# A change to a kernel

A Trainium2 kernel in raw Bass. Each change is traced through the code before it is run; then its result is given, and at the end why.

## The inputs

From the reference program:

~~~python
kernel_name = 'mk_adaln_d1_jaxref_r8_7d505d'
~~~

The reference program's inputs, by name, type and shape:

~~~text
L0_attn_X: float32 [16, 512, 128]
L0_attn_W_in: float32 [772, 128]
L0_attn_conv_w: float32 [512, 4]
L0_attn_conv_b: float32 [512]
L0_attn_dt_bias: float32 [4]
L0_attn_A_log: float32 [4]
L0_attn_D: float32 [4]
L0_attn_norm_w: float32 [256]
L0_attn_W_out: float32 [128, 256]
L0_ffn_Wg: float32 [8, 128]
L0_ffn_W1: float32 [8, 256, 128]
L0_ffn_b1: float32 [8, 256]
L0_ffn_W2: float32 [8, 256, 128]
L0_ffn_b2: float32 [8, 256]
L0_ffn_W3: float32 [8, 128, 256]
L0_ffn_b3: float32 [8, 128]
L0_c: float32 [16, 128]
L0_wmod: float32 [128, 768]
~~~

## The kernel

This version passes the check below. Parts that the changes do not touch are left out, as marked.

~~~python
from contextlib import ExitStack
import concourse.bass as bass
from concourse import mybir
ALU = mybir.AluOpType
ACT = mybir.ActivationFunctionType
F32 = mybir.dt.float32
F32R = mybir.dt.float32r
U32 = mybir.dt.uint32
P = 128
B = 16
L = 512
C = L // P
D = 128
DI = 256
NH = 4
HD = DI // NH
NCT = 4
KC = 4
E = 8
FT = 2
U = E * FT
EPS = 1e-5
SA, CA, GA, SB, CB, GB = range(6)
def program(nc, d):
    ctx = ExitStack()
    with ctx:
        def sb(name, shape, dt=F32):
            return ctx.enter_context(nc.sbuf_tensor(name, shape, dt))
        def bank(name):
            return ctx.enter_context(nc.psum_tensor(name, [P, 512], F32))
        def sem(name):
            return ctx.enter_context(nc.semaphore(name))
        ident = sb("ident", [P, P])
        upto = sb("upto", [P, P])
        upto_r = sb("upto_r", [P, P], F32R)
# ... lines 36 to 41 stand in the diff
        win_hi = sb("win_hi", [P, 772], F32R)
        win_lo = sb("win_lo", [P, 772], F32R)
        w12 = sb("w12", [P, 2 * U * P])
        w12_hi = sb("w12_hi", [P, 2 * U * P], F32R)
        w12_lo = sb("w12_lo", [P, 2 * U * P], F32R)
        w3 = sb("w3", [P, U, D])
        wout = sb("wout", [P, 2, D])
        woutn = sb("woutn", [P, 2, D])
        wg = sb("wg", [P, E])
        cols = sb("cols", [P, NCT * (KC + 1) + 2 * U + 2])
        rows = sb("rows", [P, NH * 3 * C + DI])
        b3 = sb("b3", [E, D])
        wmod = sb("wmod", [P, 6, D])
# ... lines 55 to 57 left out
        nega = sb("nega", [P, C * NH])
        conv_w = cols[:, 0:NCT * KC]
        conv_b = cols[:, NCT * KC:NCT * (KC + 1)]
        b12 = cols[:, NCT * (KC + 1):NCT * (KC + 1) + 2 * U]
        norm_w = cols[:, NCT * (KC + 1) + 2 * U:]
        dt_bias = rows[:, 0:C * NH]
# ... lines 64 to 70 stand in the diff
        rstd = sb("rstd", [P, C])
        xn = sb("xn", [P, C, D])
        h = sb("h", [P, L])
        h_hi = sb("h_hi", [P, L], F32R)
        h_lo = sb("h_lo", [P, L], F32R)
        ccol = sb("ccol", [P, P])
        gabs = sb("gabs", [P, 2 * D])
        gsign = sb("gsign", [P, 2 * D])
        gate = sb("gate", [P, 2, 2 * D])
        wo = sb("wo", [P, 2, D])
        sp = [sb(f"sp{i}", [P, C * NH]) for i in range(10)]
        dt = sb("dt", [P, C * NH])
        da = sb("da", [P, C * NH])
        da_hi = sb("da_hi", [P, C * NH], F32R)
        da_lo = sb("da_lo", [P, C * NH], F32R)
        mda_hi = sb("mda_hi", [P, 2, NH, P], F32R)
        mda_lo = sb("mda_lo", [P, 2, NH, P], F32R)
        decay = sb("decay", [P, C, NH, P])
        edge = sb("edge", [P, C, 2, NH])
        xbc = sb("xbc", [P, NCT, L])
        zs = sb("zs", [P, C, DI])
        tok = sb("tok", [P, C, DI + P])
# ... lines 93 to 99 left out
        ysum = sb("ysum", [P, C, DI])
        y = sb("y", [P, C, DI])
        ss = sb("ss", [P, C])
# ... lines 103 to 105 left out
        x1 = sb("x1", [P, 2, C, D])
        h2 = sb("h2", [P, L])
        h2_hi = sb("h2_hi", [P, 2, L], F32R)
        h2_lo = sb("h2_lo", [P, 2, L], F32R)
        logit = sb("logit", [P, C, E])
        top = sb("top", [P, C, E])
        topi = sb("topi", [P, C, E], U32)
        topf = sb("topf", [P, C, 2])
        gap = sb("gap", [P, C])
        tanh = sb("tanh", [P, C])
        wtop = sb("wtop", [P, C, 2])
        pick = sb("pick", [P, C, E])
# ... lines 118 to 126 stand in the diff
        po = bank("po")
        consts_in, win_in, w12_in, w3_in = sem("consts_in"), sem("win_in"), sem("w12_in"), sem("w3_in")
        s_vec, s_act = sem("setup_vector_step"), sem("setup_scalar_step")
        s_cs, s_mod, s_modt = sem("silu_c_ready"), sem("mod_psum"), sem("mod_ready")
        w12_ready = sem("w12_split")
# ... lines 132 to 138 stand in the diff
        var1, rstd1, xn1, ht_psum = sem("var1"), sem("rstd1"), sem("xn1"), sem("ht_psum")
        h_ready, hhi_ready, hlo_ready = sem("h_ready"), sem("hhi_ready"), sem("hlo_ready")
        dt_psum, dt_taken = sem("dt_psum"), sem("dt_taken")
        sp_neg, sp_exp, sp_w, sp_ln, da_ready = sem("sp_neg"), sem("sp_exp"), sem("sp_w"), sem("sp_ln"), sem("da_ready")
        in_psum, tap0, tapped, silued = sem("in_psum"), sem("tap0"), sem("tapped"), sem("silued")
        z_psum, z_ready = sem("z_psum"), sem("z_ready")
        mda_ready, seg_psum, decayed = sem("mda_ready"), sem("seg_psum"), sem("decayed")
        edge_psum, edge_ready = sem("edge_psum"), sem("edge_ready")
        g_psum, gm_ready, mixed = sem("g_psum"), sem("gm_ready"), sem("mixed")
        tok_psum, tok_ready = sem("tok_psum"), sem("tok_ready")
        xdt_ready, xdecay_ready, xskip_ready = sem("xdt_ready"), sem("xdecay_ready"), sem("xskip_ready")
        snew_psum, state_ready = sem("snew_psum"), sem("state_ready")
        y_psum, y_taken, y_ready, sq_ready = sem("y_psum"), sem("y_taken"), sem("y_ready"), sem("sq_ready")
        yt_psum, yt_ready, out_psum = sem("yt_psum"), sem("yt_ready"), sem("out_psum")
        ms_ready, rstdy_ready, x1_ready = sem("ms_ready"), sem("rstdy_ready"), sem("x1_ready")
        var2, rstd2, xn2, h2t_psum = sem("var2"), sem("rstd2"), sem("xn2"), sem("h2t_psum")
        h2_ready, h2hi_ready, h2lo_ready = sem("h2_ready"), sem("h2hi_ready"), sem("h2lo_ready")
        route_psum, gap_ready, tanh_ready = sem("route_psum"), sem("gap_ready"), sem("tanh_ready")
        comb_ready, combt_psum, combt_ready, b3_psum = sem("comb_ready"), sem("combt_psum"), sem("combt_ready"), sem("b3_psum")
        eg_psum, ev_psum, sg_ready, hid_ready = sem("eg_psum"), sem("ev_psum"), sem("sg_ready"), sem("hid_ready")
        o_psum, acc_ready = sem("o_psum"), sem("acc_ready")
        gated_ready, xo_ready = sem("gated_ready"), sem("xo_ready")
        def wait(eng, s, b, per, n=0):
            v = b * per + n
            if not isinstance(v, int) or v > 0:
                eng.wait_ge(s, v)
        def wide(ap, n):
            return ap.unsqueeze(2).to_broadcast([P, ap.shape[1], n])
# ... lines 167 to 170 left out
                for k in range(2):
                    steps(2 * j + 2 + k, k, 2 * j + 1 + k)
            steps(None, B % 2, B - 1)
# ... lines 174 to 180 stand in the diff
            sp_.dma_start(wmod[:, :, :], d["wmod"]).then_inc(consts_in, 16)
            xv = d["x"].rearrange("b (c p) m -> b p c m", p=P)
            ov = d["out"].rearrange("b (c p) m -> b p c m", p=P)
            sp_.dma_start(x[:, 0, :, :], xv[0]).then_inc(x_in, 16)
            sp_.wait_ge(x_in, 16)
            sp_.dma_start(x[:, 1, :, :], xv[1]).then_inc(x_in, 16)
            def steps(b, par, q):
                if b is not None and not (isinstance(b, int) and b < 2):
                    sp_.wait_ge(x1_ready, b - 1)
                    sp_.wait_ge(x_in, b * 16)
                    sp_.dma_start(x[:, par, :, :], xv[b]).then_inc(x_in, 16)
                if q is not None:
                    wait(sp_, x_out, q, 16)
                    wait(sp_, xo_ready, q, 1, 1)
                    sp_.dma_start(ov[q], xo[:, 1 - par, :, :]).then_inc(x_out, 16)
            run(sp_, steps)
            sp_.wait_ge(x_out, 16 * B)
        @block.gpsimd
        def _(pool):
# ... lines 200 to 236 stand in the diff
                            wait(pool, tok_ready, b, C, c + 1)
                            wait(pool, decayed, b, C, c + 1)
                            xt = tok[:, c, 0:DI].rearrange("p (h d) -> p h d", h=NH)
                            nc.gpsimd.tensor_tensor(out=xdt[:, c, :].rearrange("p (h d) -> p h d", h=NH), in0=xt,
                                                    in1=wide(dt[:, c * NH:(c + 1) * NH], HD), op=ALU.mult).then_inc(xdt_ready, 1)
                            if c < C - 1:
                                wait(pool, xdt_ready, b, C, c + 1)
                                nc.gpsimd.tensor_tensor(out=xdecay[:, c, :].rearrange("p (h d) -> p h d", h=NH),
                                                        in0=xdt[:, c, :].rearrange("p (h d) -> p h d", h=NH),
                                                        in1=wide(decay[:, c, :, P - 1], HD), op=ALU.mult).then_inc(xdecay_ready, 1)
                            nc.gpsimd.tensor_tensor(out=xskip[:, c, :], in0=tok[:, c, 0:DI], in1=d_row,
                                                    op=ALU.mult).then_inc(xskip_ready, 1)
                        if u == 13:
                            power(rstdy, ms, ms_ready, b, rstdy_ready)
                        if u == 14:
                            power(rstd, var, var2, b, rstd2)
                        if u == 15:
# ... lines 254 to 260 stand in the diff
                    nc.gpsimd.tensor_tensor(out=xo[:, p2, :, :], in0=acc[:, p2, :, :],
                                            in1=gate[:, p2, D:2 * D].unsqueeze(1).to_broadcast([P, C, D]),
                                            op=ALU.mult).then_inc(gated_ready, 1)
                    wait(pool, gated_ready, q, 1, 1)
                    nc.gpsimd.tensor_tensor(out=xo[:, p2, :, :], in0=xo[:, p2, :, :], in1=x1[:, p2, :, :],
                                            op=ALU.add).then_inc(xo_ready, 1)
# ... lines 267 to 273 stand in the diff
                nc.scalar.activation(mod[:, r, :], m0[:, r * B:(r + 1) * B], ACT.Copy)
            for r in (CA, CB):
                last = nc.scalar.activation(mod[:, r, :], m0[:, r * B:(r + 1) * B], ACT.Copy, bias=1.0)
            last.then_inc(s_modt, 1)
            nc.scalar.activation(sp[9][:, :], a_log, ACT.Exp).then_inc(s_act, 1)
            act.wait_ge(s_modt, 1)
            act.wait_ge(s_act, 1)
            def steps(b, par, q):
# ... lines 282 to 286 left out
                def conv_first(i):
                    wait(act, in_psum, b, NCT, i + 1)
                    nc.scalar.activation(xbc[:, i, :], (m0, m1)[i % 2][:, :], ACT.Identity, bias=conv_b[:, i:i + 1],
                                         scale=conv_w[:, i * KC + KC - 1:i * KC + KC]).then_inc(tap0, 1)
                def conv_silu(i):
                    wait(act, tapped, b, NCT, i + 1)
                    nc.scalar.activation(xbc[:, i, :], xbc[:, i, :], ACT.Silu).then_inc(silued, 1)
                def z_silu(k):
# ... lines 295 to 307 stand in the diff
                    if u == 1:
                        wait(act, ht_psum, b, 1, 1)
                        for dst, s in ((h, h_ready), (h_hi, hhi_ready)):
# ... lines 311 to 319 stand in the diff
                        conv_first(1)
                        z_silu(0)
                    if u == 4:
                        conv_first(2)
                        conv_silu(0)
                        z_silu(1)
                    if u == 5:
                        conv_first(3)
# ... lines 328 to 365 stand in the diff
            vec.wait_ge(win_in, 16)
# ... lines 367 to 373 stand in the diff
            for k in range(2):
                nc.vector.tensor_scalar(woutn[:, k, :], wout[:, k, :], norm_w[:, k:k + 1], None, ALU.mult)
            vec.wait_ge(s_act, 1)
            nc.vector.tensor_scalar(nega[:, :], sp[9][:, :], -1.0, None, ALU.mult).then_inc(const_ready, 1)
            vec.wait_ge(const_ready, 1)
            STEPS = 37
            def steps(b, par, q):
                count = [0]
                def link(ins):
# ... lines 383 to 389 stand in the diff
                    nc.vector.tensor_copy(touch[:, 0:1], stats[:, 0, 0:1])
                    for c in range(C):
# ... lines 392 to 398 stand in the diff
                        last = nc.vector.tensor_scalar(xn[:, c, :], src[:, c, :], mv[:, c, 0:1], rstd[:, c:c + 1],
                                                       ALU.subtract, ALU.mult)
                    last.then_inc(done, 1)
                def conv_taps(i):
                    wait(vec, tap0, b, NCT, i + 1)
                    for k in range(1, KC):
                        w = conv_w[:, i * KC + KC - 1 - k:i * KC + KC - k]
                        last = nc.vector.scalar_tensor_tensor(out=xbc[:, i, k:L], in0=(m0, m1)[i % 2][:, 0:L - k], scalar=w,
                                                              in1=xbc[:, i, k:L], op0=ALU.mult, op1=ALU.add)
                        if k < KC - 1:
                            link(last)
                    last.then_inc(tapped, 1)
                def y_chunk(c):
                    wait(vec, y_psum, b, C, c + 1)
                    wait(vec, xskip_ready, b, C, c + 1)
                    if c == 0:
                        nc.vector.tensor_tensor(out=ysum[:, c, :], in0=m2[:, 0:DI], in1=xskip[:, c, :],
                                                op=ALU.add).then_inc(y_taken, 1)
                        wait(vec, y_taken, b, C, c + 1)
                    else:
# ... lines 419 to 421 left out
                        nc.vector.tensor_tensor(out=ysum[:, c, :], in0=m2[:, 0:DI], in1=ysum[:, c, :],
                                                op=ALU.add).then_inc(y_taken, 1)
                        wait(vec, y_taken, b, C, c + 1)
                        link(nc.vector.tensor_tensor(out=ysum[:, c, :], in0=ysum[:, c, :], in1=xskip[:, c, :], op=ALU.add))
                    wait(vec, z_ready, b, 2, c // 2 + 1)
                    nc.vector.tensor_tensor(out=y[:, c, :], in0=ysum[:, c, :], in1=zs[:, c, :],
                                            op=ALU.mult).then_inc(y_ready, 1)
                def hidden(u):
                    e, f = u // FT, u % FT
                    wait(vec, sg_ready, q, U, u + 1)
                    wait(vec, ev_psum, q, U, u + 1)
                    if f == 0 and e >= 2:
# ... lines 434 to 463 stand in the diff
                                                       op0=ALU.add, op1=ALU.mult).then_inc(gate_taken, 1)
                        wait(vec, gate_taken, b, 1, 1)
                        link(nc.vector.tensor_scalar(gabs[:, :], gabs[:, :], 0.25, None, ALU.max))
                        wait(vec, xo_ready, b, 1, -1)
                        link(nc.vector.scalar_tensor_tensor(out=gate[:, par, :], in0=gsign[:, :], scalar=-1.0, in1=gabs[:, :],
                                                            op0=ALU.add, op1=ALU.mult))
                        nc.vector.tensor_tensor(out=wo[:, :, :], in0=woutn[:, :, :],
                                                in1=gate[:, par, 0:D].unsqueeze(1).to_broadcast([P, 2, D]),
                                                op=ALU.mult).then_inc(wo_ready, 1)
                        norm_end(x[:, par, :, :], rstd1, xn1)
                    if u == 2:
                        wait(vec, dt_psum, b, 1, 1)
                        nc.vector.tensor_tensor(out=sp[0][:, :], in0=m1[:, 0:C * NH], in1=dt_bias, op=ALU.add).then_inc(dt_taken, 1)
# ... lines 477 to 485 stand in the diff
                        link(nc.vector.reciprocal(sp[6][:, :], sp[5][:, :]))
                        nc.vector.tensor_scalar(sp[7][:, :], sp[3][:, :], 1.0, None, ALU.is_equal)
                        wait(vec, sp_ln, b, 1, 1)
                        link(nc.vector.tensor_tensor(out=sp[8][:, :], in0=sp[4][:, :], in1=sp[6][:, :], op=ALU.mult))
                        link(nc.vector.tensor_tensor(out=sp[5][:, :], in0=sp[8][:, :], in1=sp[7][:, :], op=ALU.add))
                        link(nc.vector.tensor_tensor(out=sp[6][:, :], in0=sp[5][:, :], in1=sp[2][:, :], op=ALU.mult))
                        link(nc.vector.scalar_tensor_tensor(out=dt[:, :], in0=sp[0][:, :], scalar=0.0, in1=sp[6][:, :],
                                                            op0=ALU.max, op1=ALU.add))
                        link(nc.vector.tensor_tensor(out=da[:, :], in0=dt[:, :], in1=nega[:, :], op=ALU.mult))
# ... lines 495 to 502 stand in the diff
                                                in1=upto[:, :].unsqueeze(1).to_broadcast([P, C, P]),
                                                op=ALU.mult).then_inc(gm_ready, 1)
                        wait(vec, gm_ready, b, 1, 1)
                    if 8 <= u < 8 + C:
                        c = u - 8
                        wait(vec, decayed, b, C, c + 1)
                        nc.vector.tensor_tensor(out=mix[:, c, :, :], in0=decay[:, c, :, :],
                                                in1=gm[:, c, :].unsqueeze(1).to_broadcast([P, NH, P]),
                                                op=ALU.mult).then_inc(mixed, 1)
                    if 9 <= u < 8 + C:
                        c = u - 9
                        if c == 0:
                            wait(vec, snew_psum, b, C - 1, c + 1)
                            nc.vector.tensor_copy(state[:, 0, :], m1[:, 0:DI]).then_inc(state_ready, 1)
                        else:
# ... lines 518 to 522 left out
                            nc.vector.tensor_tensor(out=state[:, c, :], in0=m1[:, 0:DI], in1=faded[:, c, :],
                                                    op=ALU.add).then_inc(state_ready, 1)
                    if 9 <= u < 9 + C:
                        y_chunk(u - 9)
                    if u == 13:
                        wait(vec, sq_ready, b, C, C)
                        nc.vector.tensor_scalar(ms[:, :], ss[:, :], 1.0 / DI, EPS, ALU.mult, ALU.add).then_inc(ms_ready, 1)
                    if u == 14:
                        wait(vec, rstdy_ready, b, 1, 1)
                        wait(vec, out_psum, b, 1, 1)
                        wait(vec, xo_ready, b, 1, -1)
                        for c in range(C):
                            last = nc.vector.scalar_tensor_tensor(out=x1[:, par, c, :], in0=m1[:, c * D:(c + 1) * D],
                                                                  scalar=rstdy[:, c:c + 1], in1=x[:, par, c, :],
# ... lines 537 to 546 stand in the diff
                    nc.vector.tensor_copy(touch[:, 1:2], logit[:, 0, 0:1])
                    for c in range(C):
# ... lines 549 to 555 left out
                    wait(vec, tanh_ready, b, 1, 1)
# ... lines 557 to 565 left out
                    nc.vector.tensor_tensor(out=comb[:, par, :, :], in0=comb[:, par, :, :], in1=pick[:, :, :],
                                            op=ALU.add).then_inc(comb_ready, 1)
                    assert count[0] == STEPS, count[0]
                    if isinstance(b, int) and b == 0:
                        vec.wait_ge(w12_in, 16)
                        nc.vector.tensor_copy(w12_hi[:, :], w12[:, :]).then_inc(w12_ready, 1)
# ... lines 572 to 576 left out
        def _(pe):
# ... lines 578 to 587 left out
            def steps(b, par, q):
# ... lines 589 to 605 left out
                def segments(c):
                    wait(pe, mda_ready, b, C, c + 1)
                    if c == 0:
                        wait(pe, z_ready, b, 2, 2)
                    elif c == 1:
                        wait(pe, tapped, b, NCT, 3)
                    else:
                        wait(pe, decayed, b, C, c - 1)
                    o = (m2, m0)[c % 2][:, :]
                    nc.tensor.matmul(o, after_r[:, :], mda_lo[:, c % 2, :, :].rearrange("p h t -> p (h t)"), start=True, stop=False)
                    nc.tensor.matmul(o, after_r[:, :], mda_hi[:, c % 2, :, :].rearrange("p h t -> p (h t)"), start=False,
                                     stop=True).then_inc(seg_psum, 1)
                def to_tokens(c):
# ... lines 619 to 628 stand in the diff
                    if c == 0:
                        wait(pe, gm_ready, b, 1, 1)
                    else:
                        wait(pe, state_ready, b, C - 1, c)
                    nc.tensor.matmul(m1[:, 0:DI], tok[:, c, DI:DI + P], xdecay[:, c, :], start=True, stop=True).then_inc(snew_psum, 1)
# ... lines 634 to 640 stand in the diff
                                                start=True, stop=True)
                    if c > 0:
                        wait(pe, state_ready, b, C - 1, c)
                        last = nc.tensor.matmul(m2[:, DI:2 * DI], xbc[:, 3, c * P:(c + 1) * P], state[:, c - 1, :],
                                                start=True, stop=True)
                    last.then_inc(y_psum, 1)
                def turn_y(c):
                    wait(pe, y_ready, b, C, c + 1)
                    wait(pe, tok_ready, b, C, C)
                    if c > 0:
                        wait(pe, yt_ready, b, C, c)
# ... lines 652 to 654 left out
                def up(u):
                    if u == 0:
                        wait(pe, h2hi_ready, q, 1, 1)
                        wait(pe, h2lo_ready, q, 1, 1)
                    if u >= 2:
                        wait(pe, hid_ready, q, U, u - 1)
                    p2 = 1 - par
                    for k, o, s in ((0, pg, eg_psum), (1, pv, ev_psum)):
                        w = slice((2 * u + k) * P, (2 * u + k + 1) * P)
# ... lines 664 to 670 stand in the diff
                                                    w3[:, FT * e + f, :], start=(f == 0), stop=(f == FT - 1))
                    last.then_inc(o_psum, 1)
# ... lines 673 to 698 stand in the diff
                        last.then_inc(dt_psum, 1)
                        project_in(0)
# ... lines 701 to 704 left out
                        project_in(2)
                        project_z(1)
# ... lines 707 to 723 stand in the diff
                        wait(pe, edge_ready, b, 1, 1)
                        wait(pe, silued, b, NCT, NCT)
                        for c in range(C):
                            t = slice(c * P, (c + 1) * P)
                            last = nc.tensor.matmul(m1[:, t], xbc[:, 2, t], xbc[:, 3, t], start=True, stop=True)
# ... lines 729 to 737 left out
                    if u == 13:
                        wait(pe, wo_ready, b, 1, 1)
                        wait(pe, state_ready, b, C - 1, C - 1)
                        wait(pe, yt_ready, b, C, C)
                        for c in range(C):
                            for k in range(2):
                                last = nc.tensor.matmul(m1[:, c * D:(c + 1) * D], yt[:, c, k, :], wo[:, k, :], start=(k == 0),
                                                        stop=(k == 1))
# ... lines 746 to 751 stand in the diff
                if q is not None:
                    down(E - 1)
                if b is not None:
                    wait(pe, h2_ready, b, 1, 1)
# ... lines 756 to 770 stand in the diff
            run(pe, steps)
def kernel(**inputs):
    import numpy as np
    import concourse.bacc as bacc
    from concourse.bass_utils import run_bass_kernel_spmd as launch
    g = {k.replace("L0_attn_", "").replace("L0_ffn_", "f_").replace("L0_", ""): np.asarray(v) for k, v in inputs.items()}
    arr = np.ascontiguousarray
    to = lambda v, n: np.broadcast_to(v, (n,) + v.shape)
    cols = np.concatenate([
# ... lines 780 to 784 left out
    data = {
        "x": g["X"],
        "win": arr(g["W_in"].T),
        "wout": arr(g["W_out"].T.reshape(2, P, D).transpose(1, 0, 2)),
        "w12": arr(np.stack([g["f_W1"].reshape(U, P, D), g["f_W2"].reshape(U, P, D)], 1).reshape(2 * U * P, D).T),
        "w3": arr(g["f_W3"].transpose(0, 2, 1).reshape(U, P, D).transpose(1, 0, 2)),
        "wg": arr(g["f_Wg"].T),
        "b3": g["f_b3"],
        "wmod": arr(g["wmod"].reshape(D, 6, D)),
        "ct": arr(g["c"].T),
        "cols": arr(cols),
        "rows": arr(to(rows, P)),
# ... lines 797 to 802 stand in the diff
    nc = bacc.Bacc("TRN2", target_bir_lowering=False, num_devices=1)
    aps = {k: nc.dram_tensor(f"in_{k}", v.shape, mybir.dt.from_np(v.dtype), kind="ExternalInput").ap() for k, v in data.items()}
    aps["out"] = nc.dram_tensor("out", (B, L, D), F32, kind="ExternalOutput").ap()
# ... lines 806 to 808 left out
~~~

## The check

Each version is built for the chip and then run in the instruction-level simulator with its race detector on. The run must end, and the outputs must be finite and agree with the reference within bounds. A version can fail by a data race, a semaphore race, a deadlock, NaN or inf, wrong values, a read of memory that it has not written, or a refusal by the build. The simulator fills memory that was never written with NaN and refuses most reads of bytes that still belong to an earlier tile. The race detector takes semaphore waits and drains, with what follows from them, as order. Queue order serves between TensorE's matmuls and transposes, except in the row-tile case below; on another engine it does not order a compute instruction's write after an earlier compute instruction's read, whatever the distance. It also counts as data races, when nothing orders them, two engines on one PSUM bank and 32-partition quadrant, reads included; two matmuls from different row tiles of one tiling mode into one bank and quadrant; and two Pool instructions in which different Q7 cores both read or both write the same 16 partitions, the cores being counted from each operand's start partition. A wait on an engine's compute instruction covers its earlier compute instructions. Most reads of SBUF or PSUM bytes last written under another tensor's name are refused, padding included.

## Change 1, to the kernel above

~~~diff
--- before.py
+++ after.py
@@ -36,6 +36,7 @@
         after = sb("after", [P, P])
         after_r = sb("after_r", [P, P], F32R)
         ones_r = sb("ones_r", [P, P], F32R)
+        one = sb("one", [P, C * NH])
         expo = sb("expo", [P, C])
         experts = sb("experts", [P, E])
         win = sb("win", [P, 772])
@@ -64,7 +65,7 @@
         a_log = rows[:, C * NH:2 * C * NH]
         d_row = rows[:, 3 * C * NH:3 * C * NH + DI]
         x = sb("x", [P, 2, C, D])
-        touch = sb("touch", [P, 2 + C])
+        touch = sb("touch", [P, 2])
         stats = sb("stats", [P, C, 6])
         mv = sb("mv", [P, C, 2])
         var = sb("var", [P, C])
@@ -118,9 +119,10 @@
         comb = sb("comb", [P, 2, C, E])
         combt = sb("combt", [E, L])
         sg = sb("sg", [P, 2, L])
-        hid = sb("hid", [P, 2, FT, L])
         acc = sb("acc", [P, 2, C, D])
-        xo = sb("xo", [P, 2, C, D])
+        hid = w12[:, 0:2 * FT * L].rearrange("p (k f t) -> p k f t", k=2, f=FT)
+        eo = w12[:, 2 * FT * L:2 * FT * L + 2 * C * D].rearrange("p (k c m) -> p k c m", k=2, c=C)
+        xo = w12[:, 2 * FT * L + 2 * C * D:].rearrange("p (k c m) -> p k c m", k=2, c=C)
         m0, m1, m2 = bank("m0"), bank("m1"), bank("m2")
         pg = [bank("pg0"), bank("pg1")]
         pv = [bank("pv0"), bank("pv1")]
@@ -132,7 +134,7 @@
         const_ready = sem("constants_ready")
         pool_const = sem("pool_constants")
         x_in, x_out = sem("x_loaded"), sem("x_stored")
-        acc_started = sem("acc_started")
+        acc_started, eo_ready = sem("acc_started"), sem("eo_ready")
         vs = sem("vector_step")
         gcol = sem("gate_column")
         gate_psum, gate_taken, wo_ready = sem("gate_psum"), sem("gate_taken"), sem("wo_ready")
@@ -174,7 +176,7 @@
         block = ctx.enter_context(nc.Block())
         @block.sync
         def _(sp_):
-            for dst, src in ((ident, "ident"), (upto, "upto"), (after, "after"), (expo, "expo"), (experts, "experts"),
+            for dst, src in ((ident, "ident"), (upto, "upto"), (after, "after"), (expo, "expo"), (one, "one"), (experts, "experts"),
                              (cols, "cols"), (rows, "rows"), (wg, "wg"), (ct, "ct"), (b3, "b3")):
                 sp_.dma_start(dst[:, :], d[src]).then_inc(consts_in, 16)
             sp_.dma_start(wout[:, :, :], d["wout"]).then_inc(consts_in, 16)
@@ -200,37 +202,43 @@
             pool.dma_start(win[:, :], d["win"]).then_inc(win_in, 16)
             pool.dma_start(w12[:, :], d["w12"]).then_inc(w12_in, 16)
             pool.dma_start(w3[:, :, :], d["w3"]).then_inc(w3_in, 16)
-            pool.wait_ge(consts_in, 16 * 12)
+            pool.wait_ge(consts_in, 16 * 13)
             pool.wait_ge(const_ready, 1)
             def power(dst, src, ready, b, done):
                 wait(pool, ready, b, 1, 1)
                 nc.gpsimd.tensor_tensor(out=dst[:, :], in0=src[:, :], in1=expo[:, :], op=ALU.pow).then_inc(done, 1)
             def steps(b, par, q):
+                def add_expert(e):
+                    p2 = 1 - par
+                    wait(pool, eo_ready, q, E, e + 1)
+                    if e > 0:
+                        wait(pool, acc_ready, q, E, e)
+                    nc.gpsimd.tensor_tensor(out=acc[:, p2, :, :], in0=acc[:, p2, :, :], in1=eo[:, e % 2, :, :],
+                                            op=ALU.add).then_inc(acc_ready, 1)
                 for u in range(U):
                     if b is not None:
                         if u == 0:
-                            wait(pool, b3_psum, b, 1)
-                            wait(pool, acc_started, b, 1)
+                            wait(pool, route_psum, b, 1)
+                            wait(pool, tanh_ready, b, 1)
                             wait(pool, comb_ready, b, 1)
                             power(rstd, var, var1, b, rstd1)
                         if u == 1:
                             wait(pool, hhi_ready, b, 1, 1)
                             nc.gpsimd.tensor_tensor(out=h_lo[:, :], in0=h[:, :], in1=h_hi[:, :].bitcast(F32),
                                                     op=ALU.subtract).then_inc(hlo_ready, 1)
+                        if u == 2:
+                            wait(pool, sp_exp, b, 1, 1)
+                            nc.gpsimd.tensor_tensor(out=sp[3][:, :], in0=sp[2][:, :], in1=one[:, :], op=ALU.add).then_inc(sp_w, 1)
                         if 4 <= u < 4 + C:
                             c = u - 4
                             if c == 0:
                                 wait(pool, da_ready, b, 1, 1)
                             if c >= 2:
                                 wait(pool, seg_psum, b, C, c - 1)
-                            if c != 1:
-                                nc.gpsimd.tensor_tensor(out=touch[:, 2 + c:3 + c], in0=expo[:, 0:1], in1=expo[:, 0:1], op=ALU.mult)
-                            for n in range(NH):
-                                k = c * NH + n
-                                nc.gpsimd.tensor_scalar(mda_hi[:, c % 2, n, :], upto[:, :], da_hi[:, k:k + 1].bitcast(F32), 1.0,
-                                                        ALU.mult, ALU.mult)
-                                last = nc.gpsimd.tensor_scalar(mda_lo[:, c % 2, n, :], upto[:, :], da_lo[:, k:k + 1].bitcast(F32),
-                                                               1.0, ALU.mult, ALU.mult)
+                            for dst, src in ((mda_hi, da_hi), (mda_lo, da_lo)):
+                                last = nc.gpsimd.tensor_tensor(out=dst[:, c % 2, :, :],
+                                                               in0=upto[:, :].unsqueeze(1).to_broadcast([P, NH, P]),
+                                                               in1=wide(src[:, c * NH:(c + 1) * NH].bitcast(F32), P), op=ALU.mult)
                             last.then_inc(mda_ready, 1)
                         if 8 <= u < 8 + C:
                             c = u - 8
@@ -254,7 +262,11 @@
                             wait(pool, h2hi_ready, b, 1, 1)
                             nc.gpsimd.tensor_tensor(out=h2_lo[:, par, :], in0=h2[:, :], in1=h2_hi[:, par, :].bitcast(F32),
                                                     op=ALU.subtract).then_inc(h2lo_ready, 1)
+                    if q is not None and u >= 4 and u % 2 == 0:
+                        add_expert(u // 2 - 2)
                 if q is not None:
+                    add_expert(E - 2)
+                    add_expert(E - 1)
                     p2 = 1 - par
                     wait(pool, acc_ready, q, E, E)
                     wait(pool, x_out, q, 16)
@@ -267,7 +279,7 @@
             run(pool, steps)
         @block.scalar
         def _(act):
-            act.wait_ge(consts_in, 16 * 12)
+            act.wait_ge(consts_in, 16 * 13)
             nc.scalar.activation(cs[:, :], ct[:, :], ACT.Silu).then_inc(s_cs, 1)
             act.wait_ge(s_mod, 1)
             for r in (SA, SB):
@@ -295,13 +307,31 @@
                     wait(act, z_psum, b, 2, k + 1)
                     nc.scalar.activation(zs[:, 2 * k:2 * k + 2, :].rearrange("p c e -> p (c e)"), m2[:, :],
                                          ACT.Silu).then_inc(z_ready, 1)
+                def weigh(e):
+                    p2 = 1 - par
+                    wait(act, o_psum, q, E, e + 1)
+                    wait(act, acc_ready, q, E, max(e - 1, 0))
+                    for c in range(C):
+                        last = nc.scalar.activation(eo[:, e % 2, c, :], po[:, c * D:(c + 1) * D], ACT.Copy,
+                                                    scale=comb[:, p2, c, e:e + 1])
+                    last.then_inc(eo_ready, 1)
                 for u in range(U):
                     if q is not None:
                         expert_silu(u)
+                        if u == 1:
+                            wait(act, combt_psum, q, 1, 1)
+                            nc.scalar.activation(combt[:, :], po[0:E, :], ACT.Copy).then_inc(combt_ready, 1)
+                        if u == 2:
+                            wait(act, b3_psum, q, 1, 1)
+                            wait(act, xo_ready, q, 1)
+                            nc.scalar.activation(acc[:, 1 - par, :, :].rearrange("p c m -> p (c m)"), po[:, :],
+                                                 ACT.Copy).then_inc(acc_started, 1)
+                        if u >= 4 and u % 2 == 0:
+                            weigh(u // 2 - 2)
                     if b is None:
                         continue
                     if u == 0:
-                        wait(act, b3_psum, b, 1)
+                        wait(act, route_psum, b, 1)
                         wait(act, comb_ready, b, 1)
                         wait(act, h2lo_ready, b, 1)
                         nc.scalar.activation(ccol[:, :], cs[:, bass.ds(b, 1)].to_broadcast([P, P]), ACT.Copy).then_inc(gcol, 1)
@@ -311,9 +341,9 @@
                             nc.scalar.activation(dst[:, :], m0[:, :], ACT.Identity, bias=mod[:, SA, bass.ds(b, 1)],
                                                  scale=mod[:, CA, bass.ds(b, 1)]).then_inc(s, 1)
                     if u == 2:
-                        conv_first(0)
                         wait(act, sp_neg, b, 1, 1)
                         nc.scalar.activation(sp[2][:, :], sp[1][:, :], ACT.Exp).then_inc(sp_exp, 1)
+                        conv_first(0)
                         wait(act, sp_w, b, 1, 1)
                         nc.scalar.activation(sp[4][:, :], sp[3][:, :], ACT.Ln).then_inc(sp_ln, 1)
                     if u == 3:
@@ -328,38 +358,37 @@
                         conv_silu(1)
                     if u == 6:
                         conv_silu(2)
+                    if u == 7:
                         conv_silu(3)
-                    if u == 7:
-                        wait(act, edge_psum, b, 1, 1)
-                        nc.scalar.activation(edge[:, :, :, :].rearrange("p c k h -> p (c k h)"), m1[:, 0:2 * C * NH],
-                                             ACT.Exp).then_inc(edge_ready, 1)
                         for c in range(C):
                             wait(act, seg_psum, b, C, c + 1)
                             nc.scalar.activation(decay[:, c, :, :].rearrange("p h t -> p (h t)"), (m2, m0)[c % 2][:, :],
                                                  ACT.Exp).then_inc(decayed, 1)
+                            if c == 1:
+                                wait(act, edge_psum, b, 1, 1)
+                                nc.scalar.activation(edge[:, :, :, :].rearrange("p c k h -> p (c k h)"), m1[:, 0:2 * C * NH],
+                                                     ACT.Exp).then_inc(edge_ready, 1)
                     for c in {8: (0, 1), 9: (2, 3)}.get(u, ()):
                         wait(act, tok_psum, b, C, c + 1)
-                        nc.scalar.activation(tok[:, c, :], m0[:, 0:DI + P], ACT.Copy).then_inc(tok_ready, 1)
-                    if 9 < u <= 9 + C:
+                        nc.scalar.activation(tok[:, c, :], (m0, m2)[c % 2][:, 0:DI + P], ACT.Copy).then_inc(tok_ready, 1)
+                    if 10 <= u < 10 + C:
                         c = u - 10
+                        wait(act, y_ready, b, C, c + 1)
+                        nc.scalar.activation(ysum[:, c, :], y[:, c, :], ACT.Square, accum_out=ss[:, c:c + 1]).then_inc(sq_ready, 1)
                         wait(act, yt_psum, b, C, c + 1)
                         nc.scalar.activation(yt[:, c, :, :].rearrange("p k t -> p (k t)"), m0[:, 0:DI],
                                              ACT.Copy).then_inc(yt_ready, 1)
-                        wait(act, sq_ready, b, C, c)
-                        nc.scalar.activation(ysum[:, c, :], y[:, c, :], ACT.Square, accum_out=ss[:, c:c + 1]).then_inc(sq_ready, 1)
                 if b is not None:
                     wait(act, h2t_psum, b, 1, 1)
-                    for dst, s in ((h2[:, :], h2_ready), (h2_hi[:, par, :], h2hi_ready)):
+                    for dst, s in ((h2_hi[:, par, :], h2hi_ready), (h2[:, :], h2_ready)):
                         nc.scalar.activation(dst, m0[:, :], ACT.Identity, bias=mod[:, SB, bass.ds(b, 1)],
                                              scale=mod[:, CB, bass.ds(b, 1)]).then_inc(s, 1)
+                if q is not None:
+                    weigh(E - 2)
+                    weigh(E - 1)
+                if b is not None:
                     wait(act, gap_ready, b, 1, 1)
                     nc.scalar.activation(tanh[:, :], gap[:, :], ACT.Tanh, scale=0.5).then_inc(tanh_ready, 1)
-                    wait(act, combt_psum, b, 1, 1)
-                    nc.scalar.activation(combt[:, :], m1[0:E, :], ACT.Copy).then_inc(combt_ready, 1)
-                    wait(act, b3_psum, b, 1, 1)
-                    wait(act, xo_ready, b, 1, -1)
-                    nc.scalar.activation(acc[:, par, :, :].rearrange("p c m -> p (c m)"), m2[:, :],
-                                         ACT.Copy).then_inc(acc_started, 1)
             run(act, steps)
         @block.vector
         def _(vec):
@@ -367,7 +396,7 @@
             nc.vector.tensor_copy(win_hi[:, :], win[:, :]).then_inc(s_vec, 1)
             vec.wait_ge(s_vec, 1)
             nc.vector.tensor_tensor(out=win_lo[:, :], in0=win[:, :], in1=win_hi[:, :].bitcast(F32), op=ALU.subtract)
-            vec.wait_ge(consts_in, 16 * 12)
+            vec.wait_ge(consts_in, 16 * 13)
             nc.vector.tensor_copy(upto_r[:, :], upto[:, :])
             nc.vector.tensor_copy(after_r[:, :], after[:, :])
             nc.vector.tensor_scalar(ones_r[:, :], upto[:, :], 0.0, 1.0, ALU.mult, ALU.add)
@@ -383,7 +412,7 @@
                     count[0] += 1
                     ins.then_inc(vs, 1)
                     wait(vec, vs, b, STEPS, count[0])
-                def norm(src, ready_var, ready_rstd, done):
+                def norm(src, ready_var):
                     for c in range(C):
                         last = nc.vector.bn_stats(stats[:, c, :], src[:, c, :])
                     link(last)
@@ -392,7 +421,6 @@
                         last = nc.vector.bn_aggr(mv[:, c, :], stats[:, c, :])
                     link(last)
                     nc.vector.tensor_scalar(var[:, :], mv[:, :, 1], EPS, None, ALU.add).then_inc(ready_var, 1)
-                    return mv
                 def norm_end(src, ready_rstd, done):
                     wait(vec, ready_rstd, b, 1, 1)
                     for c in range(C):
@@ -434,30 +462,18 @@
                         wait(vec, o_psum, q, E, e - 1)
                     nc.vector.scalar_tensor_tensor(out=hid[:, e % 2, f, :], in0=pv[u % 2][:, :], scalar=b12[:, 2 * u + 1:2 * u + 2],
                                                    in1=sg[:, u % 2, :], op0=ALU.add, op1=ALU.mult).then_inc(hid_ready, 1)
-                def accumulate(e):
-                    p2 = 1 - par
-                    wait(vec, o_psum, q, E, e + 1)
-                    if e == 0:
-                        wait(vec, acc_started, q, 1, 1)
-                    wait(vec, acc_ready, q, E, e)
-                    for c in range(C):
-                        last = nc.vector.scalar_tensor_tensor(out=acc[:, p2, c, :], in0=po[:, c * D:(c + 1) * D],
-                                                              scalar=comb[:, p2, c, e:e + 1], in1=acc[:, p2, c, :],
-                                                              op0=ALU.mult, op1=ALU.add)
-                    last.then_inc(acc_ready, 1)
+                if b is not None:
+                    wait(vec, route_psum, b, 1)
+                    wait(vec, tanh_ready, b, 1)
+                    wait(vec, h2lo_ready, b, 1)
+                    wait(vec, x_in, b, 16, 16)
+                    norm(x[:, par, :, :], var1)
                 for u in range(U):
                     if q is not None:
                         hidden(u)
-                        if u % 2 == 1 and u > 2:
-                            accumulate(u // 2 - 1)
                     if b is None:
                         continue
                     if u == 0:
-                        wait(vec, b3_psum, b, 1)
-                        wait(vec, acc_started, b, 1)
-                        wait(vec, h2lo_ready, b, 1)
-                        wait(vec, x_in, b, 16, 16)
-                        norm(x[:, par, :, :], var1, rstd1, xn1)
                         wait(vec, gate_psum, b, 1, 1)
                         link(nc.vector.tensor_scalar(gsign[:, :], m2[:, 0:2 * D], 0.0, 2.0, ALU.is_ge, ALU.mult))
                         nc.vector.scalar_tensor_tensor(out=gabs[:, :], in0=gsign[:, :], scalar=-1.0, in1=m2[:, 0:2 * D],
@@ -477,9 +493,6 @@
                         wait(vec, dt_taken, b, 1, 1)
                         nc.vector.scalar_tensor_tensor(out=sp[1][:, :], in0=sp[0][:, :], scalar=-1.0, in1=sp[0][:, :],
                                                        op0=ALU.mult, op1=ALU.min).then_inc(sp_neg, 1)
-                        wait(vec, sp_exp, b, 1, 1)
-                        nc.vector.tensor_scalar(sp[3][:, :], sp[2][:, :], 1.0, None, ALU.add).then_inc(sp_w, 1)
-                        conv_taps(0)
                     if u == 3:
                         wait(vec, sp_w, b, 1, 1)
                         link(nc.vector.tensor_scalar(sp[5][:, :], sp[3][:, :], -1.0, 1e-30, ALU.add, ALU.max))
@@ -495,8 +508,8 @@
                         link(nc.vector.tensor_copy(da_hi[:, :], da[:, :]))
                         nc.vector.tensor_tensor(out=da_lo[:, :], in0=da[:, :], in1=da_hi[:, :].bitcast(F32),
                                                 op=ALU.subtract).then_inc(da_ready, 1)
-                    if 3 <= u < 6:
-                        conv_taps(u - 2)
+                    if 3 <= u < 7:
+                        conv_taps(u - 3)
                     if u == 8:
                         wait(vec, g_psum, b, 1, 1)
                         nc.vector.tensor_tensor(out=gm[:, :, :], in0=m1[:, :].rearrange("p (c t) -> p c t", c=C),
@@ -537,10 +550,8 @@
                                                                   op0=ALU.mult, op1=ALU.add)
                         last.then_inc(x1_ready, 1)
                         wait(vec, x1_ready, b, 1, 1)
-                        norm(x1[:, par, :, :], var2, rstd2, xn2)
+                        norm(x1[:, par, :, :], var2)
                         norm_end(x1[:, par, :, :], rstd2, xn2)
-                if q is not None:
-                    accumulate(E - 1)
                 if b is not None:
                     wait(vec, route_psum, b, 1, 1)
                     link(nc.vector.tensor_copy(logit[:, :, :].rearrange("p c e -> p (c e)"), m1[:, 0:C * E]))
@@ -619,10 +630,10 @@
                     if c == 0:
                         wait(pe, silued, b, NCT, NCT)
                         wait(pe, decayed, b, C, C)
-                    else:
-                        wait(pe, tok_ready, b, C, c)
+                    elif c >= 2:
+                        wait(pe, tok_ready, b, C, c - 1)
                     for i in range(3):
-                        last = nc.tensor.transpose(m0[:, i * P:(i + 1) * P], xbc[:, i, c * P:(c + 1) * P], ident[:, :])
+                        last = nc.tensor.transpose((m0, m2)[c % 2][:, i * P:(i + 1) * P], xbc[:, i, c * P:(c + 1) * P], ident[:, :])
                     last.then_inc(tok_psum, 1)
                 def new_state(c):
                     wait(pe, xdecay_ready, b, C - 1, c + 1)
@@ -634,7 +645,9 @@
                 def outputs(c):
                     wait(pe, mixed, b, C, c + 1)
                     wait(pe, xdt_ready, b, C, c + 1)
-                    if c > 0:
+                    if c == 0:
+                        wait(pe, tok_ready, b, C, C)
+                    else:
                         wait(pe, y_taken, b, C, c)
                     for n in range(NH):
                         last = nc.tensor.matmul(m2[:, n * HD:(n + 1) * HD], mix[:, c, n, :], xdt[:, c, n * HD:(n + 1) * HD],
@@ -664,7 +677,10 @@
                         split_mm(o[u % 2][:, :], (w12_hi[:, w], w12_lo[:, w]), (h2_hi[:, p2, :], h2_lo[:, p2, :])).then_inc(s, 1)
                 def down(e):
                     wait(pe, hid_ready, q, U, FT * (e + 1))
-                    wait(pe, acc_ready, q, E, e)
+                    if e == 0:
+                        wait(pe, acc_started, q, 1, 1)
+                    else:
+                        wait(pe, eo_ready, q, E, e)
                     for c in range(C):
                         for f in range(FT):
                             last = nc.tensor.matmul(po[:, c * D:(c + 1) * D], hid[:, e % 2, f, c * P:(c + 1) * P],
@@ -673,26 +689,38 @@
                 for u in range(U):
                     if q is not None:
                         up(u)
-                        if u >= 2 and u % 2 == 0:
+                        if u == 1:
+                            wait(pe, comb_ready, q, 1, 1)
+                            wait(pe, eo_ready, q, E)
+                            for c in range(C):
+                                last = nc.tensor.transpose(po[0:E, c * P:(c + 1) * P], comb[:, 1 - par, c, :], ident[:, :])
+                            last.then_inc(combt_psum, 1)
+                        if u == 2:
+                            wait(pe, combt_ready, q, 1, 1)
+                            for c in range(C):
+                                last = nc.tensor.matmul(po[:, c * D:(c + 1) * D], combt[:, c * P:(c + 1) * P], b3[:, :], start=True,
+                                                        stop=True)
+                            last.then_inc(b3_psum, 1)
+                        if u >= 3 and u % 2 == 1:
                             down(u // 2 - 1)
                     if b is None:
                         continue
                     if u == 0:
-                        wait(pe, acc_started, b, 1)
-                        wait(pe, comb_ready, b, 1)
-                        wait(pe, h2lo_ready, b, 1)
+                        wait(pe, y_taken, b, C)
                         wait(pe, gcol, b, 1, 1)
                         for k, r in ((0, GA), (1, GB)):
                             last = nc.tensor.matmul(m2[:, k * D:(k + 1) * D], ccol[:, :], wmod[:, r, :], start=True, stop=True)
                         last.then_inc(gate_psum, 1)
                     if u == 1:
                         wait(pe, xn1, b, 1, 1)
+                        wait(pe, h2_ready, b, 1)
                         for c in range(C):
                             last = nc.tensor.transpose(m0[:, c * P:(c + 1) * P], xn[:, c, :], ident[:, :])
                         last.then_inc(ht_psum, 1)
                     if u == 2:
                         wait(pe, hhi_ready, b, 1, 1)
                         wait(pe, hlo_ready, b, 1, 1)
+                        wait(pe, comb_ready, b, 1)
                         for c in range(C):
                             t = slice(c * P, (c + 1) * P)
                             last = split_mm(m1[:, c * NH:(c + 1) * NH], (h_hi[:, t], h_lo[:, t]), (win_hi[:, 768:772], win_lo[:, 768:772]))
@@ -707,17 +735,16 @@
                     if u == 5:
                         project_in(3)
                     if u == 6:
+                        segments(0)
+                        segments(1)
+                    if u == 7:
                         wait(pe, tapped, b, NCT, NCT)
-                        wait(pe, da_ready, b, 1, 1)
                         for c in range(C):
                             for k, w in enumerate((upto_r, ones_r)):
                                 o = m1[:, (2 * c + k) * NH:(2 * c + k + 1) * NH]
                                 nc.tensor.matmul(o, w[:, :], da_lo[:, c * NH:(c + 1) * NH], start=True, stop=False)
                                 last = nc.tensor.matmul(o, w[:, :], da_hi[:, c * NH:(c + 1) * NH], start=False, stop=True)
                         last.then_inc(edge_psum, 1)
-                        segments(0)
-                        segments(1)
-                    if u == 7:
                         segments(2)
                         segments(3)
                     if u == 8:
@@ -746,6 +773,7 @@
                         last.then_inc(out_psum, 1)
                 if b is not None:
                     wait(pe, xn2, b, 1, 1)
+                    wait(pe, yt_ready, b, C, C)
                     for c in range(C):
                         last = nc.tensor.transpose(m0[:, c * P:(c + 1) * P], xn[:, c, :], ident[:, :])
                     last.then_inc(h2t_psum, 1)
@@ -756,15 +784,6 @@
                     for c in range(C):
                         last = nc.tensor.matmul(m1[:, c * E:(c + 1) * E], h2[:, c * P:(c + 1) * P], wg[:, :], start=True, stop=True)
                     last.then_inc(route_psum, 1)
-                    wait(pe, comb_ready, b, 1, 1)
-                    for c in range(C):
-                        last = nc.tensor.transpose(m1[0:E, c * P:(c + 1) * P], comb[:, par, c, :], ident[:, :])
-                    last.then_inc(combt_psum, 1)
-                    wait(pe, combt_ready, b, 1, 1)
-                    wait(pe, y_taken, b, C, C)
-                    for c in range(C):
-                        last = nc.tensor.matmul(m2[:, c * D:(c + 1) * D], combt[:, c * P:(c + 1) * P], b3[:, :], start=True, stop=True)
-                    last.then_inc(b3_psum, 1)
                 if isinstance(b, int) and b == 0:
                     pe.wait_ge(w12_ready, 2)
                     pe.wait_ge(w3_in, 16)
@@ -797,6 +816,7 @@
         "ident": np.eye(P, dtype=np.float32),
         "upto": np.triu(np.ones((P, P), np.float32)),
         "after": np.tril(np.ones((P, P), np.float32), -1),
+        "one": np.ones((P, C * NH), np.float32),
         "expo": np.full((P, C), -0.5, np.float32),
         "experts": arr(to(np.arange(E, dtype=np.float32), P)),
     }
~~~

### Trace

1. The hunks, in order.
- Allocation: `one` [P,16] is added and `touch` shrinks to [P,2]. `hid`, `eo`, `xo` become views of `w12`.
- Semaphores: `eo_ready` is added.
- Sync: a thirteenth constants DMA loads `one`. The Pool, scalar and vector waits become 16*13.
- Pool: `add_expert`, u=0 waits, `sp[3]` at u=2, `mda_hi`/`mda_lo` as broadcast products, and the last two adds.
- Scalar: `weigh`, `combt` and the `acc` start from `po` at u=1 and 2, moved `edge`, tokens from m0/m2, Square before `yt`. The order of `h2_hi` and `h2` is swapped.
- Vector: `accumulate` is removed, `norm` precedes the loop, `sp[3]` is removed, and taps run at u=3..6.
- PE: `po` gets the comb transpose and the b3 product. `down` moves to odd u; segments, edges and the `h2t` wait change.
- Host: data for `one`.

2. Do the views fit? `w12` has 2*16*128 = 4096 columns. `hid` takes 2*2*512 = 2048, `eo` 2*4*128 = 1024, and `xo` the last 1024. No overlap. SBUF use falls. All accesses use the name `w12`, so the rule on another tensor's name is not touched. The raw weights are read by the vector split at the end of b=0, and PE has `pe.wait_ge(w12_ready, 2)` before any `up` of q=0. The first `hid` write waits `ev_psum`, the first `eo` write waits `o_psum`, and the first `xo` write waits `acc_ready`; all follow. Closed.

3. Constants: ten listed DMAs before, plus `wout` and `wmod`, gave 12. With `one` there are 13, and the three printed waits use 13. PE's setup lines are left out; `s_cs` and `gcol` come from scalar work after its wait.

4. The `po` chain, for q=0. At u=1 PE waits `comb_ready` 1 and transposes into `po`; scalar reads it and raises `combt_ready`. At u=2 PE writes the b3 product after that, scalar copies `po` to `acc` and raises `acc_started`. `down(0)` at u=3 waits `acc_started` 1. `down(1)` at u=5 waits `eo_ready` 1, from `weigh(0)` at scalar u=4. For the next q, `wait(pe, eo_ready, q, E)` protects the bank: 8 for q=1. The two engines are ordered on the bank at each turn.

5. Can the tail deadlock? `down(6)` at u=15 needs `eo_ready` 6, from `weigh(5)` at scalar u=14. Scalar then waits `h2t_psum` before `weigh(6)`. On PE the `h2t_psum` transposes come after `out_psum` and before `down(E - 1)`, so they do not wait for `weigh(6)`. `weigh(6)` has `o_psum` 7 from `down(6)`; then `down(7)` gets `eo_ready` 7, and `weigh(7)` follows. PE next computes the routing logits, and vector produces `gap_ready`. No cycle.

6. Slots of `eo`: `weigh(2)` waits `acc_ready` 1, so `add_expert(0)` has read slot 0. `weigh(7)` waits 6, which covers `add_expert(5)`, the former reader of slot 1. In `add_expert(0)`, `eo_ready` 1 follows `acc_started` on the same scalar engine, so the initial `acc` is covered. `comb` slot par is rewritten by vector only after `tanh_ready` b, which scalar raises after the older `weigh(7)`. Closed.

7. Softplus: scalar Exp raises `sp_exp`; Pool at u=2 writes `sp[3]` from `sp[2]` and `one`; scalar Ln and vector u=3 wait `sp_w`. All operands are SBUF fp32, legal for Pool. No cycle: scalar issues Exp ahead of the `sp_w` wait.

8. Segments and tokens: `segments(0)` and `(1)` at u=6 go to m2 and m0, after `z_ready` 2 and `tapped` 3. At u=7 the edge matmuls write m1 after `tapped` 4. `segments(2)` needs `decayed` 1, which scalar raises before its edge wait. Tokens alternate m0 and m2 after `decayed` 4, and c=2 waits `tok_ready` 1. `outputs(0)` waits `tok_ready` 4 before overwriting m2. These close.

9. Now the swap at the scalar tail:
`for dst, s in ((h2_hi[:, par, :], h2hi_ready), (h2[:, :], h2_ready)):`
For b=0, the first ACTIVATE writes `h2_hi[:, 0, :]` and raises `h2hi_ready` to 1. The second writes `h2` and raises `h2_ready` to 1. Who reads `h2`? PE waits `h2_ready`, so its read is covered. Pool at u=15 has
`wait(pool, h2hi_ready, b, 1, 1)`
followed by `out=h2_lo[:, par, :], in0=h2[:, :], in1=h2_hi[:, par, :].bitcast(F32)`.
In the old order, `h2hi_ready` belonged to the later instruction and so covered the earlier write of `h2`. Now it belongs to the earlier one and says nothing of `h2`.

10. Could a hidden line supply the missing wait? The hunk header starts at old line 254, and its first context line is the `h2hi_ready` wait; the printed line before it is `if u == 15:`. Nothing is left out between them. Could an earlier Pool wait cover it? `var2` at u=14 comes from vector before `xn2`, hence before the transposes that feed `h2`. `eo_ready` reached by Pool at u=14 is from `weigh(5)`, also before these activations. `add_expert(6)` and `(7)` come after the read. None covers the `h2` write.

11. In time, the second ACTIVATE has 512 columns per partition. The Trainium skill's ScalarE page ("ScalarE: Activation LUTs") gives about 0.83 ns per element plus a fixed cost, so the write is in progress when Pool is released by the first. For b=0 Pool can read bytes never written; for b=1 it can read the previous batch's `h2`. The two accesses touch all 512 columns on 128 partitions with nothing ordering them. The same pair at `h` is safe: there `h` is first and `h_hi` second.

12. Remaining places: `ht` into m0 waits `h2_ready` b, which now belongs to the later of the two activations reading m0, so that use is sound. `ysum` is overwritten by Square after `y_ready`, which follows vector's read. The 37 links are unchanged, since `accumulate` had none.

13. Weighing: one fault is certain in the order graph, the unordered scalar write and Pool read of `h2` at the end of b=0, before any output is stored. Stale or unwritten data is its possible consequence. The forecast is a data race, reported on `h2`.

Verdict before the run: it fails with a data race (chance of passing: 4 in 100).

### Result

The version failed with a data race.

~~~text
RaceCondition: Single-core race (core 0)
READ(h2) without proper synchronization with prior op WRITE(h2) which is Activation instruction #40, but this READ is only synchronized with Activation instructions through #39.
Prior Instruction I-579 : ACT Activation out=[dt.float32@h2_set:[[512, 128], [1, 512]]] in=[dt.float32@m0_set:[[512, 128], [1, 512]], dt.float32@mod_set+48:[[96, 128], [1, 1]], dt.float32@mod_set+64:[[96, 128], [1, 1]], 0] func=ActivationFunctionType.Identity  update:S[h2_ready]++1
Current Instruction I-170 :  PL TensorTensor wait:S[h2hi_ready]>=1 out=[dt.float32r@h2_lo_set:[[1024, 128], [1, 512]]] in=[dt.float32@h2_set:[[512, 128], [1, 512]], dt.float32@h2_hi_set:[[1024, 128], [1, 512]]] op=AluOpType.subtract  update:S[h2lo_ready]++1
~~~

## Trying a fix

Step 9 found this fault. The message's WRITE(h2) is I-579, Activation #40, which raises `h2_ready`. The READ(h2) is Pool's I-170; its wait for `h2hi_ready` >= 1 covers Activation only through #39, the `h2_hi` write. Pool must wait for `h2_ready`, which covers both writes and keeps the new order.

~~~diff
--- before.py
+++ after.py
@@ -260,5 +260,5 @@
                             power(rstd, var, var2, b, rstd2)
                         if u == 15:
-                            wait(pool, h2hi_ready, b, 1, 1)
+                            wait(pool, h2_ready, b, 1, 1)
                             nc.gpsimd.tensor_tensor(out=h2_lo[:, par, :], in0=h2[:, :], in1=h2_hi[:, par, :].bitcast(F32),
                                                     op=ALU.subtract).then_inc(h2lo_ready, 1)
~~~

`h2_ready` b+1 comes from the second ACTIVATE, so it orders both operands before Pool's subtraction. Scalar issues the two ACTIVATEs back to back, before `weigh(E - 2)`, so no cycle arises. The next increment follows scalar's `h2lo_ready` wait, which comes after this Pool wait, so no semaphore race is added. No space changes. The remaining risk is a second fault in the moved `po`, token or tail work that this race hid; the printed waits there appear to close. Chance of passing: 84 in 100.

The patched version passed the check.

The pass confirms that waiting `h2_ready` cures the race on `h2`. That count comes from the later activation, so it also covers the `h2_hi` write. The swapped order stays, so `h2_hi` is still announced first. What is given up is Pool starting before the `h2` write ends, which was the race itself. The printed lines show no other place to mend. The patched version was not run on a chip.

## Why change 1 failed

The deciding rule is the check's: a wait on an engine's compute instruction covers its earlier compute instructions, not a later one. Before the change `h2` was written first and `h2_hi` second, so Pool's unchanged wait covered both.

The result on a chip could be wrong (not run there): the Trainium skill's architecture overview says engines run in parallel, synchronize only through semaphores, and that unsynced concurrent access to the same memory is a real hazard.

The trace in hindsight. The forecast was right. Steps 9 and 10 decided it, and both hold: the first paired the swapped tuple with Pool's wait, and the second showed that no other Pool wait covers the write. The patched version passed, so the places closed in steps 2 to 8 and 12 trip nothing in the check. Step 3's remark on PE's setup rests partly on left-out lines.

To carry over. When a change swaps two producers on one engine that raise separate semaphores, recheck every consumer that waits on only one of them: the wait that used to name the later producer may now name the earlier one.
